# A change to a kernel

A Trainium2 kernel in raw Bass. Each change is traced through the code before it is run; then its result is given, and at the end why.

## The inputs

From the reference program:

~~~python
kernel_name = 'mk_flamingo_gated_d2_seqx_r8_19c38b'
~~~

The reference program's inputs, by name, type and shape:

~~~text
x: float32 [8, 128, 512]
ctx_4096: float32 [8, 128, 512]
mask_1x1xSxS2_ff0: float32 [1, 1, 128, 128]
g_xattn: float32 [2]
g_ffn: float32 [2]
L0_xattn_q_proj_w: float32 [4096, 512]
L0_xattn_k_proj_w: float32 [1024, 512]
L0_xattn_v_proj_w: float32 [1024, 512]
L0_xattn_o_proj_w: float32 [512, 4096]
L0_xattn_q_norm_w: float32 [128]
L0_xattn_k_norm_w: float32 [128]
L0_ffn_up: float32 [16, 32, 128]
L0_ffn_down: float32 [16, 128, 32]
L0_ffn_perm: int32 [512]
L1_xattn_Wt: float32 [128, 128]
L1_xattn_Wp: float32 [128, 128]
L1_xattn_Wg: float32 [128, 128]
L1_xattn_Wz: float32 [128, 16]
L1_xattn_gn_w: float32 [128]
L1_xattn_gn_b: float32 [128]
L1_ffn_gate_w: float32 [8, 512]
L1_ffn_gate_b: float32 [8]
L1_ffn_expert_w: float32 [8, 512, 512]
L1_ffn_expert_b: float32 [8, 512]
~~~

## The kernel

This version passes the check below. Parts that the changes do not touch are left out, as marked.

~~~python
from contextlib import ExitStack
import concourse.bass as bass
from concourse.bass import IndirectOffsetOnAxis
from concourse import mybir
F32 = mybir.dt.float32
F32R = mybir.dt.float32r
I32 = mybir.dt.int32
ALU = mybir.AluOpType
ACT = mybir.ActivationFunctionType
LN_EXP_SET = "natural_log_exp_and_others"
AX_X = mybir.AxisListType.X
P = 128
B = 8
HB = B // 2
D = 512
KT = D // P
T = B * P
HG = 4
G = 8
UNITS = G * B
E = 8
# ... lines 22 to 28 stand in the diff
RSTD, SHIFT, TOKEN = D, D + 1, D + 2
ORDER = (6, 7, 4, 5, 0, 1, 2, 3)
SLOTS = 6
NOWHERE = 1e9
# ... lines 33 to 36 left out
THIRDS = ((0, HB), (HB, HB + 2), (HB + 2, B))
def reached(eng, sem, value):
    if not (isinstance(value, int) and value <= 0):
        eng.wait_ge(sem, value)
def per_block(col, n):
    return col.unsqueeze(2).to_broadcast([P, col.shape[1], n])
def blocks(ap, k=HG):
    return ap.rearrange("p (k n) -> p k n", k=k)
def newton_rsqrt(eng, sem, count, half, seed, tmp, out, three_halves):
    eng.tensor_tensor(tmp, seed, seed, ALU.mult).then_inc(sem, 1)
    eng.wait_ge(sem, count + 1)
    eng.tensor_tensor(tmp, tmp, half, ALU.mult).then_inc(sem, 1)
    eng.wait_ge(sem, count + 2)
    eng.tensor_tensor(tmp, three_halves[:, 0:tmp.shape[1]], tmp, ALU.subtract).then_inc(sem, 1)
    eng.wait_ge(sem, count + 3)
    return eng.tensor_tensor(out, seed, tmp, ALU.mult)
def layernorm_stats(dve, s, b, step, count):
    dve.bn_stats(s.bn[:, b, :], s.x[:, b, :]).then_inc(step, 1)
    dve.wait_ge(step, count + 1)
    return dve.bn_aggr(s.mv[:, b, :], s.bn[:, b, :])
def updates_with_stats(dve, s, update, updated, bn_done, mv_done, xval_done, groups):
    for lo, hi in groups:
        for i in range(lo, hi + 2):
            if i < hi:
                update(i).then_inc(updated, 1)
            if lo + 1 <= i <= hi:
                dve.wait_ge(updated, i)
                dve.bn_stats(s.bn[:, i - 1, :], s.x[:, i - 1, :]).then_inc(bn_done, 1)
            if i >= lo + 2:
                dve.wait_ge(bn_done, i - 1)
                dve.bn_aggr(s.mv[:, i - 2, :], s.bn[:, i - 2, :]).then_inc(mv_done, 1)
        layernorm_var(dve, s, mv_done, hi, slice(lo, hi)).then_inc(xval_done, 1)
def negated_shift(dve, s, cols, rstd, shift):
    return dve.scalar_tensor_tensor(out=shift[:, cols], in0=s.mv[:, cols, 0], scalar=-1.0, in1=rstd[:, cols],
                                    op0=ALU.mult, op1=ALU.mult)
def layernorm_var(dve, s, step, count, cols):
    dve.wait_ge(step, count)
    return dve.tensor_scalar(s.xval[:, cols], s.mv[:, cols, 1], EPS, 0.5, ALU.add, ALU.mult)
# ... lines 75 to 77 left out
    def sb(self, name, shape, dt=F32):
        return self.ctx.enter_context(self.nc.sbuf_tensor(name, shape, dt))
    def sem(self, name):
        self.sems.append(self.nc.alloc_semaphore(name))
        return self.sems[-1]
# ... lines 83 to 85 left out
def project_kv(nc, d, s):
    with ExitStack() as ctx:
# ... lines 88 to 93 left out
        junk = m.sb("kv_junk", [P, D])
# ... lines 95 to 100 left out
        ss = m.sb("k_ss", [P, 2, HG])
        lnss = m.sb("k_lnss", [P, 2, HG])
        seed = m.sb("k_seed", [P, 2, HG])
        val = m.sb("k_val", [P, 2, HG])
        tmp = m.sb("k_tmp", [P, 2, HG])
        rstd = m.sb("k_rstd", [P, 2, HG])
# ... lines 107 to 124 left out
        sumsq_done, ln_done, seed_done = m.sem("k_sumsq"), m.sem("k_ln"), m.sem("k_seeded")
        newton, rstd_done = m.sem("k_newton"), m.sem("k_rstd_done")
# ... lines 127 to 139 left out
        stage = ExitStack()
        block = stage.enter_context(nc.Block())
        @block.sync
        def _(sp):
            for kt in range(KT):
                sp.dma_start(ctx_raw[:, kt, 0:HALF], d.ctxT[:, kt, 0:HALF]).then_inc(first_ld[kt], 16)
                sp.dma_start(w_raw[:, 0, kt, :], d.kv_w[0][:, kt, :]).then_inc(first_ld[kt], 16)
            sp.dma_start(ctx_raw[:, :, HALF:T], d.ctxT[:, :, HALF:T]).then_inc(ctx_ld, 16)
# ... lines 148 to 156 left out
            for i in range(NU):
# ... lines 158 to 163 left out
                if i < NK:
                    sp.wait_ge(kT_copied, i + 1)
                    sp.dma_start(d.kT_scr[4 * w:4 * w + 4, :, b * P:(b + 1) * P].rearrange("g d t -> d g t"),
                                 blocks(kT_st[:, i % 2, :])).then_inc(kT_stored[i % 2], 16)
                else:
                    sp.wait_ge(v_copied, i - NK + 1)
                    sp.dma_start(d.v_scr[4 * (w - 2):4 * (w - 2) + 4, :, b, :].rearrange("g t d -> t g d"),
                                 blocks(v_st[:, i % 2, :])).then_inc(v_stored[i % 2], 16)
                if i == 3 * B + 2:
# ... lines 173 to 177 left out
                    sp.dma_start(s.mask[:, :], d.mask).then_inc(first_ld[2], 16)
# ... lines 179 to 182 left out
        def _(act):
            for kt in range(KT):
                act.wait_ge(first_ld[kt], 32)
                act.activation(ctx_hi[:, kt, 0:HALF], ctx_raw[:, kt, 0:HALF], ACT.Copy).then_inc(ctx_hi_done, 1)
            act.wait_ge(ctx_ld, 16)
            for kt in range(KT):
                act.activation(ctx_hi[:, kt, HALF:T], ctx_raw[:, kt, HALF:T], ACT.Copy).then_inc(ctx_hi_done, 1)
# ... lines 190 to 192 left out
            for i in range(NU):
                if i < NK:
# ... lines 195 to 202 left out
                    last.then_inc(sumsq_done, 1)
                    act.wait_ge(sumsq_done, i + 1)
                    act.activation(lnss[:, i % 2, :], ss[:, i % 2, :], ACT.Ln, bias=s.eps[:, 0:1], scale=1.0 / P)\
                        .then_inc(ln_done, 1)
                    act.wait_ge(ln_done, i + 1)
                    act.activation(seed[:, i % 2, :], lnss[:, i % 2, :], ACT.Exp, scale=-0.5).then_inc(seed_done, 1)
                else:
# ... lines 210 to 213 left out
                    act.activation(v_st[:, i % 2, :], kv_ps[i % 3][:, :], ACT.Copy).then_inc(v_copied, 1)
                if i == NK - 1:
                    act.wait_ge(xval_done, 1)
                    act.activation(xtmp[:, :], xval[:, :], ACT.Ln, scale=2.0).then_inc(xln_ln, 1)
                    act.wait_ge(xln_ln, 1)
                    act.activation(xseed[:, :], xtmp[:, :], ACT.Exp, scale=-0.5).then_inc(xseed_done, 1)
# ... lines 220 to 225 left out
        def _(pool):
            pool.memset(s.c15[:, :], 1.5).then_inc(s.c15_set, 1)
            pool.wait_ge(s.c15_set, 1)
            for i in range(NK):
                pool.wait_ge(sumsq_done, i + 1)
                reached(pool, rstd_done, i)
                pool.tensor_scalar(val[:, i % 2, :], ss[:, i % 2, :], 0.5 / P, 0.5 * EPS, ALU.mult, ALU.add)\
                    .then_inc(newton, 1)
                pool.wait_ge(seed_done, i + 1)
                pool.wait_ge(newton, 4 * i + 1)
                reached(pool, k_scaled, i - 1)
                newton_rsqrt(pool, newton, 4 * i + 1, val[:, i % 2, :], seed[:, i % 2, :], tmp[:, i % 2, :],
                             rstd[:, i % 2, :], s.c15).then_inc(rstd_done, 1)
# ... lines 239 to 242 left out
        def _(dve):
            dve.memset(s.eps[:, :], EPS).then_inc(s.eps_set, 1)
# ... lines 245 to 268 left out
            for i in range(NU):
                w, b = divmod(i, B)
                if i < NK:
                    dve.wait_ge(rstd_done, i + 1)
                    dve.wait_ge(kv_done, i + 1)
                    reached(dve, kT_done, i - 1)
                    dve.tensor_tensor(blocks(k_sb[:, i % 2, :]), blocks(kv_ps[i % 3][:, :]),
                                      per_block(rstd[:, i % 2, :], P), ALU.mult).then_inc(k_scaled, 1)
# ... lines 277 to 292 left out
                if i == HB + B:
                    dve.wait_ge(stats_step, 2 * B)
                    dve.tensor_scalar(xval[:, :], mv[:, :, 1], EPS, 0.5, ALU.add, ALU.mult).then_inc(xval_done, 1)
# ... lines 296 to 308 left out
        def _(pe):
            for i in range(NU):
# ... lines 311 to 316 left out
                tok = slice(b * P, (b + 1) * P)
                for kt in range(KT):
# ... lines 319 to 322 left out
                    hi, lo = w_hi[:, w % 2, kt, :], w_lo[:, w % 2, kt, :]
                    pe.matmul(kv_ps[i % 3][:, :], ctx_hi[:, kt, tok], hi, start=(kt == 0), stop=False)
                    pe.matmul(kv_ps[i % 3][:, :], ctx_lo[:, kt, tok], hi, start=False, stop=False)
                    last = pe.matmul(kv_ps[i % 3][:, :], ctx_hi[:, kt, tok], lo, start=False, stop=(kt == KT - 1))
                last.then_inc(kv_done, 1)
                if 2 <= i < NK + 2:
# ... lines 329 to 333 left out
                    for h in range(HG):
                        last = pe.transpose(kT_ps[n % 2][:, h * P:(h + 1) * P], k_sb[:, n % 2, h * P:(h + 1) * P],
                                            s.ident[:, :])
                    last.then_inc(kT_done, 1)
                if XT0 <= i < XT0 + B:
# ... lines 339 to 341 left out
                    for kt in range(KT):
                        last = pe.transpose(xT_ps[n % 2][:, kt * P:(kt + 1) * P], xln[:, n % 2, kt * P:(kt + 1) * P],
                                            s.ident[:, :])
                    last.then_inc(xT_done, 1)
        stage.close()
        m.clear_sems()
def attention(nc, d, s, block):
    with ExitStack() as ctx:
        m = Mem(nc, ctx)
        wq_raw, wo_raw = s.w_raw[:, 0, :, :], s.w_raw[:, 1, :, :]
        odd_hi, odd_lo = s.at("odd_hi", [P, 2, KT, D], 80, F32R), s.at("odd_lo", [P, 2, KT, D], 96, F32R)
        mv, xln2 = s.mv, s.hid
        wq_hi, wo_hi = [[w[:, i, :, :] for w in (s.w_hi, odd_hi)] for i in range(2)]
        wq_lo, wo_lo = [[w[:, i, :, :] for w in (s.w_lo, odd_lo)] for i in range(2)]
# ... lines 356 to 380 stand in the diff
        v_ld = [m.sem(f"v_ld{i}") for i in range(2)]
        wq_hi_done, wo_hi_done = m.sem("wq_hi_done"), m.sem("wo_hi_done")
        wq_lo_done, wo_lo_done = m.sem("wq_lo_done"), m.sem("wo_lo_done")
        x_step, xval_done = m.sem("x1_step"), s.xval2_done
# ... lines 385 to 395 stand in the diff
        pv_done, oT_hi_done, oT_lo_done = m.sem("pv_done"), m.sem("oT_hi_done"), m.sem("oT_lo_done")
        o_done, acc_done = m.sem("o_done"), m.sem("acc_done")
        s.stage_sems = m.sems
        s.q_done, s.o_done, s.acc_done, s.pT_lo_done, s.oT_lo_done = q_done, o_done, acc_done, pT_lo_done, oT_lo_done
        xT_ps, z_ps = [s.ps[i] for i in (0, 1, 4, 5)], [s.ps[i] for i in (0, 3, 0, 1)]
# ... lines 401 to 410 stand in the diff
            for b in range(2, B):
                step(-1, 1, b)
            for b in range(B):
                step(0, 0, b)
            with eng.Fori(0, (G - 2) // 2) as r:
                for b in range(B):
                    step(2 * r + 1, 1, b)
                for b in range(B):
                    step(2 * r + 2, 0, b)
            for b in range(B):
# ... lines 421 to 426 stand in the diff
                def v_half(c):
                    reached(sp, v_hi_done, 8 * g - 4 + 4 * c)
                    reached(sp, v_lo_done, 8 * g - 4 + 4 * c)
                    sp.dma_start(v_raw[:, 4 * c:4 * c + 4, :], d.v_scr[g, :, 4 * c:4 * c + 4, :])\
                        .then_inc(v_ld[c], 16)
                def kT_half(c):
# ... lines 433 to 456 stand in the diff
                sp.dma_start(dst, src).then_inc(s.gate_ld, 16)
            fill(0)
            sp.wait_ge(s.exp_b_split, 2)
            sp.dma_start(d.exp_b2[0], s.exp_b_hi[:, :].bitcast(F32)).then_inc(s.exp_b_stored, 16)
            sp.dma_start(d.exp_b2[1], s.exp_b_lo[:, :].bitcast(F32)).then_inc(s.exp_b_stored, 16)
            sp.wait_ge(q_done, 8 * G - 8)
            sp.wait_ge(o_done, 8 * G - 8)
            sp.dma_start(s.ctx_nat[:, :, :], d.ctx).then_inc(s.ctx_nat_ld, 16)
        @block.scalar
        def _(act):
            act.wait_ge(qeps_set, 1)
            def oT_split(u, b, g, odd):
                act.wait_ge(pv_done, u + 1)
                reached(act, o_done, u)
                act.activation(oT_hi[:, :], oT_ps[:, :], ACT.Copy).then_inc(oT_hi_done, 1)
            def exps(u, b, g, odd):
                act.wait_ge(max_done, u + 1)
                for h in range(HG):
                    last = act.activation(p_sb[:, b % 2, h * P:(h + 1) * P], p_sb[:, b % 2, h * P:(h + 1) * P],
                                          ACT.Exp, bias=nmax[:, b % 2, h:h + 1],
# ... lines 477 to 485 stand in the diff
                act.activation(pT_hi[:, :], pT_ps[:, :], ACT.Copy).then_inc(pT_hi_done, 1)
            def wq_split(kt):
                def stage(u, b, g, odd):
                    if b or (isinstance(g, int) and g == 0):
                        return
                    act.wait_ge(wq_ld, 16 * g)
                    reached(act, q_done, 8 * g - 8)
                    act.activation(wq_hi[odd][:, kt, :], wq_raw[:, kt, :], ACT.Copy).then_inc(wq_hi_done, 1)
                return stage
            def wo_split(h):
                def stage(u, b, g, odd):
                    if b:
                        return
                    reached(act, wo_ld, 16 * g)
                    reached(act, o_done, 8 * g - 8)
                    act.activation(wo_hi[odd][:, h, :], wo_raw[:, h, :], ACT.Copy).then_inc(wo_hi_done, 1)
                return stage
            def v_split(u, b, g, odd):
# ... lines 504 to 521 stand in the diff
                    act.activation(s.exp_b_hi[:, :], s.exp_b[:, :], ACT.Copy).then_inc(s.exp_b_split, 1)
            def seed_ln2(u, b, g, odd):
                if after(u, b, g, HB - 1):
                    act.wait_ge(xval_done, 1)
                    act.activation(s.xtmp[:, 0:HB], s.xval[:, 0:HB], ACT.Ln, scale=2.0).then_inc(xln_ln, 1)
                    act.wait_ge(xln_ln, 1)
                    act.activation(s.xseed[:, 0:HB], s.xtmp[:, 0:HB], ACT.Exp, scale=-0.5).then_inc(xseed_done, 1)
            def copy_xT(u, b, g, odd):
                if after(u, b, g, HB - 1):
                    act.wait_ge(s.exp_b_stored, 32)
                    for n in (0, 1, 2):
                        act.wait_ge(xT_done, n + 1)
                        act.activation(s.xT2[:, :, n * P:(n + 1) * P], blocks(xT_ps[n][:, :]), ACT.Copy)\
                            .then_inc(xT_copied[1], 1)
            def copy_z(*bs):
                for n in bs:
                    act.wait_ge(s.z_done, n + 1)
                    act.activation(s.z[:, n, :], z_ps[n][:, :], ACT.Copy).then_inc(s.z_copied[1], 1)
            def copy_z01(u, b, g, odd):
                if after(u, b, g, B - 2):
                    copy_z(0, 1)
# ... lines 543 to 551 stand in the diff
                pool.wait_ge(v_hi_done, u + 1)
                pool.tensor_tensor(v_lo[:, b % 4, :], v_raw[:, b, :], v_hi[:, b % 4, :].bitcast(F32), ALU.subtract)\
                    .then_inc(v_lo_done, 1)
            def normalize(u, b, g, odd):
                pool.wait_ge(rsum_done, u + 1)
                pool.tensor_tensor(blocks(p_sb[:, b % 2, :]), blocks(p_sb[:, b % 2, :]),
                                   per_block(rsum[:, b % 2, :], P), ALU.mult).then_inc(p_done, 1)
            def wq_split(kt):
                def stage(u, b, g, odd):
                    if b or (isinstance(g, int) and g == 0):
                        return
                    pool.wait_ge(wq_hi_done, 4 * g - 3 + kt)
                    pool.tensor_tensor(wq_lo[odd][:, kt, :], wq_raw[:, kt, :], wq_hi[odd][:, kt, :].bitcast(F32),
                                       ALU.subtract).then_inc(wq_lo_done, 1)
                return stage
            def wo_split(h):
                def stage(u, b, g, odd):
                    if b:
                        return
                    pool.wait_ge(wo_hi_done, 4 * g + h + 1)
                    pool.tensor_tensor(wo_lo[odd][:, h, :], wo_raw[:, h, :], wo_hi[odd][:, h, :].bitcast(F32),
# ... lines 573 to 584 stand in the diff
            def rstd_ln2(u, b, g, odd):
                if after(u, b, g, HB - 1):
                    pool.wait_ge(xseed_done, 1)
                    newton_rsqrt(pool, xnewton, 0, s.xval[:, 0:HB], s.xseed[:, 0:HB], s.xtmp[:, 0:HB],
                                 s.xrstd[:, 0:HB], s.c15).then_inc(xrstd_done, 1)
                    pool.wait_ge(xrstd_done, 1)
                    pool.wait_ge(q_done, 8 * G - 8)
# ... lines 592 to 599 stand in the diff
            dve.memset(s.ones[:, :], 1.0).then_inc(s.ones_set, 1)
            dve.memset(s.gate_c[:, :, :], 0.0).then_inc(s.ones_set, 1)
            dve.memset(s.zero[:, :], 0.0).then_inc(s.ones_set, 1)
            dve.wait_ge(s.ones_set, 3)
# ... lines 604 to 609 stand in the diff
                dve.wait_ge(oT_hi_done, u + 1)
# ... lines 611 to 633 stand in the diff
                dve.reciprocal(rsum[:, b % 2, :], psum_[:, b % 2, :]).then_inc(rsum_done, 1)
            def pT_split(u, b, g, odd):
                dve.wait_ge(pT_hi_done, u + 1)
                dve.tensor_tensor(pT_lo[:, :], pT_ps[:, :], pT_hi[:, :].bitcast(F32), ALU.subtract)\
                    .then_inc(pT_lo_done, 1)
            def accumulate(u, b, g, odd):
                dve.wait_ge(o_done, u + 1)
                reached(dve, acc_done, u)
                dve.scalar_tensor_tensor(out=s.x[:, b, :], in0=o_ps[b % 2][:, :], scalar=s.tgates[:, 0:1],
                                         in1=s.x[:, b, :], op0=ALU.mult, op1=ALU.add).then_inc(acc_done, 1)
            def x_stats(u, b, g, odd):
                if isinstance(g, int) and g == G - 1:
                    dve.wait_ge(acc_done, u + 1)
                    layernorm_stats(dve, s, b, x_step, 2 * b).then_inc(x_step, 1)
                    if b % HB == HB - 1:
                        layernorm_var(dve, s, x_step, 2 * (b + 1), slice(b + 1 - HB, b + 1)).then_inc(xval_done, 1)
            def split_bias(u, b, g, odd):
                if isinstance(g, int) and g == 0 and b == B - 1:
# ... lines 652 to 654 left out
            def copy_xT(u, b, g, odd):
                if after(u, b, g, HB - 1):
                    dve.wait_ge(s.exp_b_stored, 32)
                    for n in (3,):
                        dve.wait_ge(xT_done, n + 1)
                        dve.tensor_copy(s.xT2[:, :, n * P:(n + 1) * P], blocks(xT_ps[n][:, :])).then_inc(xT_copied[0], 1)
            def normalise_ln2(u, b, g, odd):
                if after(u, b, g, HB - 1):
                    dve.wait_ge(xrstd_done, 1)
                    dve.wait_ge(q_done, 8 * G - 8)
                    dve.wait_ge(o_done, 8 * G - 8)
# ... lines 666 to 701 stand in the diff
                for h in range(HG):
                    last = pe.transpose(pT_ps[:, h * P:(h + 1) * P], p_sb[:, b % 2, h * P:(h + 1) * P],
                                        s.ident[:, :])
                last.then_inc(pT_done, 1)
            def o_proj(u, b, g, odd):
# ... lines 707 to 710 left out
                for h in range(HG):
# ... lines 712 to 716 left out
                    last = pe.matmul(o_ps[b % 2][:, :], oh, wo_lo[odd][:, h, :], start=False, stop=(h == HG - 1))
                last.then_inc(o_done, 1)
            def values(u, b, g, odd):
                pe.wait_ge(pT_lo_done, u + 1)
                pe.wait_ge(v_lo_done, u + 1)
                if isinstance(u, int) and u == 0:
                    pe.wait_ge(mT_copied, 1)
                reached(pe, oT_lo_done, u)
                pe.matmul(oT_ps[:, :], v_hi[:, b % 4, :], pT_hi[:, :], start=True, stop=False)
                pe.matmul(oT_ps[:, :], v_lo[:, b % 4, :], pT_hi[:, :], start=False, stop=False)
                pe.matmul(oT_ps[:, :], v_hi[:, b % 4, :], pT_lo[:, :], start=False, stop=True).then_inc(pv_done, 1)
# ... lines 728 to 735 stand in the diff
                        for kt in range(KT):
                            last = pe.transpose(xT_ps[n][:, kt * P:(kt + 1) * P], xln2[:, n, kt * P:(kt + 1) * P],
                                                s.ident[:, :])
                        last.then_inc(xT_done, 1)
            def z_product(n):
                pe.matmul(z_ps[n][:, :], s.mT[:, :], s.ctx_nat[:, n, :], start=True, stop=True).then_inc(s.z_done, 1)
# ... lines 742 to 748 stand in the diff
            def z2(u, b, g, odd):
                if after(u, b, g, B - 1):
                    pe.wait_ge(xT_copied[1], 1)
                    z_product(2)
            def z3(u, b, g, odd):
                if after(u, b, g, B - 1):
                    pe.wait_ge(xT_copied[1], 2)
# ... lines 756 to 763 stand in the diff
        mv, xval, xseed, xtmp, xrstd = s.mv, s.xval, s.xseed, s.xtmp, s.xrstd
        xshift = m.sb("xshift2", [P, B])
        hid, xln2 = s.hid, s.hid
        xT, yU, xg, yT = s.xT2, s.yU, s.xg, s.yT
# ... lines 768 to 775 left out
        newton, xrstd_done, xshift_done = s.xnewton2, s.xrstd2_done, m.sem("xshift2_done")
# ... lines 777 to 800 left out
        xT_ps, z_ps = [s.ps[i] for i in (0, 1, 4, 5)], {4: s.ps[6], 5: s.ps[7], 6: s.ps[2], 7: s.ps[3]}
        up_ps = [s.pairs[i] for i in (3, 1, 2)]
        yT_ps, g_ps = s.ps[0:2], s.ps[6:8]
        y_ps, p_ps, sm_ps = [s.ps[i] for i in (0, 2, 3)], [s.ps[i] for i in (4, 5, 0, 2)], s.ps[1]
        att_ps = s.ps[6]
        PACKS = 3 * KT
        H1 = slice(HB, B)
        ZA, ZD = (4, 5), (6, 7)
        def pack(k):
            if k < KT:
                return k, slice(0, HALF)
# ... lines 812 to 820 left out
        def _(sp):
            for c in range(2):
                for pair in range(2):
                    if c == 0:
                        sp.wait_ge(xT_copied[1], 2 + pair)
                        reached(sp, xT_copied[0], pair)
                    else:
                        sp.wait_ge(xT_copied[1], 4 + pair)
                        sp.wait_ge(xT_copied[0], 2 + pair)
# ... lines 830 to 842 left out
        def _(act):
            def copy_z(b):
                act.wait_ge(z_done, b + 1)
                act.activation(s.z[:, b, :], z_ps[b][:, :], ACT.Copy).then_inc(z_copied[1], 1)
            copy_z(4)
            act.wait_ge(xval_done, 2)
            act.activation(xtmp[:, H1], xval[:, H1], ACT.Ln, scale=2.0).then_inc(xln_ln, 1)
            act.wait_ge(xln_ln, 2)
            act.activation(xseed[:, H1], xtmp[:, H1], ACT.Exp, scale=-0.5).then_inc(xseed_done, 1)
            def normalise2(b):
                act.activation(xln2[:, b, :], s.x[:, b, :], ACT.Identity, bias=xshift[:, b:b + 1],
                               scale=xrstd[:, b:b + 1]).then_inc(xln_done[2], 1)
            def copy_xT(b):
# ... lines 856 to 858 left out
            def copy_g(b):
                act.wait_ge(g_done, b + 1)
                act.activation(s.g[:, b, :], g_ps[b % 2][:, :], ACT.Copy).then_inc(g_copied, 1)
            def seed3(c):
# ... lines 863 to 865 left out
                act.activation(xln3[:, cols], mv[:, cols, 1], ACT.Ln, bias=s.eps[:, 0:1]).then_inc(xln3_ln, 1)
                act.wait_ge(xln3_ln, c + 1)
                act.activation(xseed[:, cols], xln3[:, cols], ACT.Exp, scale=-0.5).then_inc(xseed3_done, 1)
            def normalise3(c):
                act.wait_ge(xshift3_done, c + 1)
                for b in range(*THIRDS[c]):
                    reached(act, p_done, b - HB + 1)
                    act.activation(xln[:, b % HB, :], s.x[:, b, :], ACT.Identity, bias=xshift[:, b:b + 1],
                                   scale=xrstd[:, b:b + 1]).then_inc(xln3_done, 1)
# ... lines 875 to 881 left out
            for k in range(PACKS):
                toks = pack(k)[1]
# ... lines 884 to 889 left out
            def centre(*bs):
                act.wait_ge(col_step, 3)
                for b in bs:
                    act.activation(s.z[:, b, :], s.z[:, b, :], ACT.Identity, bias=s.nmean[:, b:b + 1]).then_inc(centred, 1)
# ... lines 894 to 908 left out
            act.activation(yln[:, :], yvar[:, :], ACT.Ln, bias=s.eps[:, 0:1]).then_inc(yln_done, 1)
            act.wait_ge(yln_done, 1)
            act.activation(yseed[:, :], yln[:, :], ACT.Exp, scale=-0.5).then_inc(yseed_done, 1)
        @block.gpsimd
        def _(pool):
            def scale_ctx(bs):
                for b in bs:
                    pool.tensor_scalar(ctx_res[:, b, :], s.ctx_nat[:, b, :], s.tgates[:, 1:2], s.tb[:, 0:1],
                                       ALU.mult, ALU.add).then_inc(ctx_scaled, 1)
            def scatter(c, jt):
                lo, hi = THIRDS[c]
                pool.wait_ge(yT_copied, c * KT + jt + 1)
                pool.indirect_dma_start(out=d.yT_scr[c],
                                        out_offset=IndirectOffsetOnAxis(ap=s.perm_col[:, jt:jt + 1], axis=0),
                                        in_=yT[:, jt, lo * P:hi * P], in_offset=None).then_inc(scattered[c], 16)
            def rstd3(c):
# ... lines 925 to 927 left out
                newton_rsqrt(pool, newton3, 3 * c, xval[:, cols], xseed[:, cols], xtmp[:, cols], xrstd[:, cols],
                             s.c15).then_inc(xrstd3_done, 1)
# ... lines 930 to 932 left out
            def add_ctx(*bs):
                for b in bs:
                    pool.wait_ge(ctx_scaled, b + 1)
                    pool.wait_ge(x_done, b + 1)
                    pool.tensor_tensor(ctx_res[:, b, :], s.x[:, b, :], ctx_res[:, b, :], ALU.add).then_inc(res_done, 1)
# ... lines 938 to 965 left out
        def _(dve):
# ... lines 967 to 972 left out
            def copy_xT(b):
                dve.wait_ge(xT_done, b + 1)
                dve.tensor_copy(xT[:, :, b * P:(b + 1) * P], blocks(xT_ps[b % 4][:, :])).then_inc(xT_copied[0], 1)
# ... lines 976 to 994 left out
            for k in range(PACKS):
                jt, toks = pack(k)
# ... lines 997 to 1007 left out
            def product(b):
# ... lines 1009 to 1011 left out
                dve.tensor_tensor_reduce(out=prod[:, b % 2, :], in0=p_ps[b % 4][:, :], in1=s.g[:, b, :],
                                         scale=1.0, scalar=0.0, op0=ALU.mult, op1=ALU.add,
                                         accum_out=row[:, b:b + 1]).then_inc(row_done, 1)
# ... lines 1015 to 1056 left out
        def _(pe):
# ... lines 1058 to 1096 left out
            for k in range(PACKS + 1):
                if k < PACKS:
                    jt, toks = pack(k)
# ... lines 1100 to 1108 left out
                if k:
                    n = k - 1
                    jt, toks = pack(n)
# ... lines 1112 to 1148 left out
def experts(nc, d, s, block):
    with ExitStack() as ctx:
# ... lines 1151 to 1168 left out
        newton, xrstd_done, xshift_done = m.sem("newton4"), m.sem("xrstd4_done"), m.sem("xshift4_done")
# ... lines 1170 to 1187 left out
        def run(stages):
            last = max(-ahead for _, ahead in stages)
            first = max(ahead for _, ahead in stages)
            for i in range(-first, TILES + last):
                for stage, ahead in stages:
                    if 0 <= i + ahead < TILES:
                        stage(i + ahead)
        @block.sync
        def _(sp):
# ... lines 1197 to 1215 left out
        def _(act):
            def seed(c):
# ... lines 1218 to 1249 left out
            def normalise(t):
# ... lines 1251 to 1253 left out
                act.activation(xn[:, t % 2, :], xs[:, slot, 0:D], ACT.Identity, bias=xs[:, slot, SHIFT:SHIFT + 1],
                               scale=xs[:, slot, RSTD:RSTD + 1]).then_inc(xn_done, 1)
# ... lines 1256 to 1264 left out
        def _(pool):
            def rstd(c):
# ... lines 1267 to 1292 left out
        def _(dve):
# ... lines 1294 to 1436 left out
        def _(pe):
# ... lines 1438 to 1533 left out
    d.ident, d.qw, d.kw, d.mask = a["ident"], a["q_norm"], a["k_norm"], a["mask"]
    d.g_xattn, d.g_ffn = a["g_xattn"].to_broadcast([P, 2]), a["g_ffn"].to_broadcast([P, 2])
    d.wq, d.wo = a["wq_l"], a["wo_l"]
# ... lines 1537 to 1559 left out
        s.ps = [s.pairs[i // 2][:, i % 2, :] for i in range(8)]
        m.sb("arena", [P, ARENA // 4])
        arena = nc.sbuf_base - ARENA
        s.at = lambda name, shape, kb, dt=F32: nc.alloc_sbuf_tensor_at(name, shape, dt, offset=arena + 1024 * kb)
        s.x = s.at("x_sb", [P, B, D], 0)
        s.xT_hi, s.xT_lo = s.at("xT_hi", [P, KT, T], 16, F32R), s.at("xT_lo", [P, KT, T], 32, F32R)
# ... lines 1566 to 1574 left out
        s.ident = m.sb("ident_sb", [P, P])
        s.gates, s.tgates = m.sb("gates", [P, 4]), m.sb("tgates", [P, 4])
        s.eps, s.eps_set = m.sb("eps", [P, 1]), m.sem("eps_set")
        s.c15, s.c15_set = m.sb("three_halves", [P, B]), m.sem("three_halves_set")
# ... lines 1579 to 1591 left out
        s.ones, s.steps, s.fold = m.sb("ones", [P, P]), m.sb("steps", [P, EXTRA]), m.sb("fold", [P, E])
# ... lines 1593 to 1597 left out
        s.filled, s.ones_set, s.exp_b_ld = m.sem("filled"), m.sem("ones_set"), m.sem("exp_b_ld")
# ... lines 1599 to 1678 left out
~~~

## The check

Each version is built for the chip and then run in the instruction-level simulator with its race detector on. The run must end, and the outputs must be finite and agree with the reference within bounds. A version can fail by a data race, a semaphore race, a deadlock, NaN or inf, wrong values, a read of memory that it has not written, or a refusal by the build. The simulator fills memory that was never written with NaN and refuses most reads of bytes that still belong to an earlier tile.

## Change 1, to the kernel above

~~~diff
--- before.py
+++ after.py
@@ -22,7 +22,9 @@
 FH = 16
 FD = D // FH
 HALF = 512
+ROWS = 32
 EPS = 1e-5
+QAHEAD = 6
 EXTRA = B - 1
 TILES = E + EXTRA
 ROW = D + 4
@@ -356,25 +358,27 @@
         kT, v_raw, mask = s.kT, s.v_raw, s.mask
         v_hi = m.sb("v_hi", [P, 4, P], F32R)
         v_lo = m.sb("v_lo", [P, 4, P], F32R)
-        junk = m.sb("q_junk", [P, D])
-        q_sb = m.sb("q_sb", [P, 2, D])
-        qT_sb = m.sb("qT_sb", [P, 2, D])
+        sq = s.at("q_sq", [P, HG, HALF], 118)
+        qT_sb = m.sb("qT_sb", [P, 2, HG, HALF])
+        same = m.sb("same_row", [P, ROWS])
+        picked = m.sb("picked", [P, 2 * HB, ROWS])
         p_sb = m.sb("p_sb", [P, 2, D])
         pT_hi = m.sb("pT_hi", [P, D], F32R)
         pT_lo = m.sb("pT_lo", [P, D], F32R)
         oT_hi = m.sb("oT_hi", [P, D], F32R)
         oT_lo = m.sb("oT_lo", [P, D], F32R)
-        ss = m.sb("q_ss", [P, 2, HG])
-        lnss = m.sb("q_lnss", [P, 2, HG])
-        seed = m.sb("q_seed", [P, 2, HG])
-        val = m.sb("q_val", [P, 2, HG])
-        tmp = m.sb("q_tmp", [P, 2, HG])
-        rstd = m.sb("q_rstd", [P, 2, HG])
+        ss = m.sb("q_ss", [P, 2, HG * HB])
+        lnss = m.sb("q_lnss", [P, 2, HG * HB])
+        seed = m.sb("q_seed", [P, 2, HG * HB])
+        val = m.sb("q_val", [P, 2, HG * HB])
+        tmp = m.sb("q_tmp", [P, 2, HG * HB])
+        rstd = m.sb("q_rstd", [P, 2, HG * HB])
         nmax = m.sb("nmax", [P, 2, HG])
         psum_ = m.sb("prob_sum", [P, 2, HG])
         rsum = m.sb("rsum", [P, 2, HG])
         qeps = m.sb("qeps", [P, 1])
-        qeps_set = m.sem("qeps_set")
+        three_halves = m.sb("three_halves_q", [P, HG * HB])
+        qeps_set, three_halves_set = m.sem("qeps_set"), m.sem("three_halves_q_set")
         mT_done, mT_copied = m.sem("mT_done"), s.mT_copied
         wq_ld, wo_ld = m.sem("wq_ld"), m.sem("wo_ld")
         kT_ld = [m.sem(f"kT_ld{i}") for i in range(2)]
@@ -385,11 +389,12 @@
         xln_ln, xseed_done, xnewton, xrstd_done = s.xln2_ln, s.xseed2_done, s.xnewton2, s.xrstd2_done
         xln_done, xT_done, xT_copied = s.xln2_done, s.xT2_done, s.xT2_copied
         v_hi_done, v_lo_done = m.sem("v_hi_done"), m.sem("v_lo_done")
-        q_done, q_scaled = m.sem("q_done"), m.sem("q_scaled")
+        q_done, squared = m.sem("q_done"), m.sem("q_squared")
+        ss_done, same_done, picked_done = m.sem("ss_done"), m.sem("same_row_done"), m.sem("ss_picked")
         sumsq_done, ln_done, seed_done = m.sem("q_sumsq"), m.sem("q_ln"), m.sem("q_seeded")
         newton, rstd_done = m.sem("q_newton"), m.sem("q_rstd_done")
         half_done = m.sem("q_half_done")
-        qT_done, qT_copied = m.sem("qT_done"), m.sem("qT_copied")
+        qT_copied = m.sem("qT_copied")
         s_done, masked, max_done = m.sem("s_done"), m.sem("masked"), m.sem("max_done")
         exp_done, rsum_done, p_done = m.sem("exp_done"), m.sem("rsum_done"), m.sem("p_done")
         pT_done, pT_hi_done, pT_lo_done = m.sem("pT_done"), m.sem("pT_hi_done"), m.sem("pT_lo_done")
@@ -401,10 +406,11 @@
         def after(u, b, g, last):
             return isinstance(g, int) and g == G - 1 and b == last
         q_ps, o_ps = s.ps[0:2], s.ps[2:4]
-        qT_ps, s_ps, pT_ps, oT_ps = s.ps[4], s.ps[5], s.ps[6], s.ps[7]
-        def run(eng, stages):
+        ss_ps, s_ps, pT_ps, oT_ps = s.ps[4], s.ps[5], s.ps[6], s.ps[7]
+        def run(eng, stages, last_stages):
             def step(g, odd, b):
-                for stage, ahead in stages:
+                last = isinstance(g, int) and 8 * g + b >= UNITS - QAHEAD
+                for stage, ahead in last_stages if last else stages:
                     u = 8 * g + b + ahead
                     if not isinstance(u, int) or 0 <= u < UNITS:
                         stage(u, (b + ahead) % B, g + (b + ahead) // B, (odd + (b + ahead) // B) % 2)
@@ -421,6 +427,8 @@
                 step(G - 1, 1, b)
             for b in range(4):
                 step(G, 0, b)
+        def unit_of(b):
+            return b // HB, b % HB, slice(b // HB * HALF, (b // HB + 1) * HALF)
         @block.sync
         def _(sp):
             def loads(g):
@@ -433,24 +441,29 @@
                     reached(sp, s_done, 8 * g - 4 + 4 * c)
                     sp.dma_start(kT[:, c * HALF:(c + 1) * HALF], d.kT_scr[g, :, c * HALF:(c + 1) * HALF])\
                         .then_inc(kT_ld[c], 16)
-                reached(sp, wq_lo_done, 4 * g - 4)
-                sp.dma_start(wq_raw[:, :, :], d.wq[g, :, :, :]).then_inc(wq_ld, 16)
                 reached(sp, wo_lo_done, 4 * g)
                 sp.dma_start(wo_raw[:, :, :], d.wo[g, :, :, :]).then_inc(wo_ld, 16)
-                if isinstance(g, int):
+                if isinstance(g, int) and g == 1:
                     sp.dma_start(s.exp_b[:, :], d.exp_b).then_inc(s.exp_b_ld, 16)
                 v_half(0)
                 kT_half(0)
+                if not (isinstance(g, int) and g == G - 1):
+                    load_wq(g + 1)
                 fill(g)
                 v_half(1)
                 kT_half(1)
+            def load_wq(g):
+                reached(sp, wq_lo_done, 4 * g - 4)
+                sp.dma_start(wq_raw[:, :, :], d.wq[g, :, :, :]).then_inc(wq_ld, 16)
             def fill(e):
                 sp.dma_start(d.sorted_x[e].rearrange("(p k) n -> p (k n)", p=P), d.empty).then_inc(s.filled, 16)
+            load_wq(1)
             for q in range(2):
                 sp.wait_ge(s.v_stored[q], 16 * B)
             loads(1)
-            with sp.Fori(2, G) as g:
+            with sp.Fori(2, G - 1) as g:
                 loads(g)
+            loads(G - 1)
             for dst, src in ((s.gate_w[:, :, :], d.gate_w), (s.gate_b[:, :], d.gate_b), (s.eid[:, :], d.eid),
                              (s.rows_before[:, :], d.rows_before), (s.upto[:, :, :], d.upto), (s.base[:, :], d.base),
                              (s.extra_row[:, :], d.extra_row), (s.token[:, :], d.token), (s.fold[:, :], d.fold)):
@@ -477,9 +490,13 @@
                                           accum_out=psum_[:, b % 2, h:h + 1])
                 last.then_inc(exp_done, 1)
             def qT_copy(u, b, g, odd):
-                act.wait_ge(qT_done, u + 1)
-                reached(act, s_done, u - 1)
-                act.activation(qT_sb[:, b % 2, :], qT_ps[:, :], ACT.Copy).then_inc(qT_copied, 1)
+                c, h, _ = unit_of(b)
+                act.wait_ge(q_done, u + 1)
+                reached(act, s_done, u - h - 4)
+                act.activation(qT_sb[:, c, h, :], q_ps[b % 2][:, :], ACT.Copy).then_inc(qT_copied, 1)
+            def square(u, b, g, odd):
+                reached(act, ss_done, 4 * g + b // 2 - 1)
+                act.activation(sq[:, b % HG, :], q_ps[b % 2][:, :], ACT.Square).then_inc(squared, 1)
             def pT_split(u, b, g, odd):
                 act.wait_ge(pT_done, u + 1)
                 reached(act, pv_done, u)
@@ -504,18 +521,15 @@
                 reached(act, v_ld[b // 4], 16 * g)
                 reached(act, pv_done, u - 3)
                 act.activation(v_hi[:, b % 4, :], v_raw[:, b, :], ACT.Copy).then_inc(v_hi_done, 1)
-            def q_stats(u, b, g, odd):
-                act.wait_ge(q_done, u + 1)
-                reached(act, half_done, u - 1)
-                reached(act, sumsq_done, u)
-                for h in range(HG):
-                    last = act.activation(junk[:, h * P:(h + 1) * P], q_ps[b % 2][:, h * P:(h + 1) * P],
-                                          ACT.Square, accum_out=ss[:, b % 2, h:h + 1])
-                last.then_inc(sumsq_done, 1)
-                act.wait_ge(sumsq_done, u + 1)
-                act.activation(lnss[:, b % 2, :], ss[:, b % 2, :], ACT.Ln, bias=qeps[:, 0:1]).then_inc(ln_done, 1)
-                act.wait_ge(ln_done, u + 1)
-                act.activation(seed[:, b % 2, :], lnss[:, b % 2, :], ACT.Exp, scale=-0.5).then_inc(seed_done, 1)
+            def q_seed(u, b, g, odd):
+                c, h, _ = unit_of(b)
+                if h < HG - 1:
+                    return
+                act.wait_ge(sumsq_done, 4 * g + 2 * c + 2)
+                reached(act, rstd_done, 2 * g + c - 1)
+                act.activation(lnss[:, c, :], ss[:, c, :], ACT.Ln, bias=qeps[:, 0:1]).then_inc(ln_done, 1)
+                act.wait_ge(ln_done, 2 * g + c + 1)
+                act.activation(seed[:, c, :], lnss[:, c, :], ACT.Exp, scale=-0.5).then_inc(seed_done, 1)
             def split_bias(u, b, g, odd):
                 if isinstance(g, int) and g == 0 and b == B - 2:
                     act.wait_ge(s.exp_b_ld, 16)
@@ -543,9 +557,11 @@
             def copy_z23(u, b, g, odd):
                 if after(u, b, g, B - 1):
                     copy_z(2, 3)
-            run(act, [(oT_split, -2), (exps, 0), (copy_z01, 0), (qT_copy, 1), (pT_split, -1), (copy_xT, -4), (copy_z23, -2),
-                      (v_split, 2), (q_stats, 2), (seed_ln2, -3), (split_bias, 0)]
-                + [(wq_split(kt), 7 - kt) for kt in range(KT)] + [(wo_split(h), 4 - h) for h in range(HG)])
+            weights = [(wq_split(kt), 10 - kt) for kt in range(KT)] + [(wo_split(h), 4 - h) for h in range(HG)]
+            run(act, [(oT_split, -2), (qT_copy, 5), (square, 5)] + weights
+                + [(exps, 0), (q_seed, 4), (pT_split, -1), (v_split, 2), (split_bias, 0)],
+                [(oT_split, -2), (qT_copy, 5), (square, 5), (pT_split, -1), (v_split, 2), (exps, 0), (q_seed, 4), (copy_z01, 0),
+                 (copy_xT, -4), (copy_z23, -2), (seed_ln2, -3)])
         @block.gpsimd
         def _(pool):
             def v_split(u, b, g, odd):
@@ -573,12 +589,15 @@
                                        ALU.subtract).then_inc(wo_lo_done, 1)
                 return stage
             def q_rstd(u, b, g, odd):
-                pool.wait_ge(half_done, u + 1)
-                pool.wait_ge(seed_done, u + 1)
-                reached(pool, rstd_done, u)
-                reached(pool, q_scaled, u - 1)
-                newton_rsqrt(pool, newton, 3 * u, val[:, b % 2, :], seed[:, b % 2, :], tmp[:, b % 2, :],
-                             rstd[:, b % 2, :], s.c15).then_inc(rstd_done, 1)
+                c, h, _ = unit_of(b)
+                if h < HG - 1:
+                    return
+                pool.wait_ge(half_done, 2 * g + c + 1)
+                pool.wait_ge(seed_done, 2 * g + c + 1)
+                reached(pool, rstd_done, 2 * g + c)
+                reached(pool, masked, u - 7)
+                newton_rsqrt(pool, newton, 3 * (2 * g + c), val[:, c, :], seed[:, c, :], tmp[:, c, :],
+                             rstd[:, c, :], three_halves).then_inc(rstd_done, 1)
             def normalise_x(n):
                 pool.tensor_scalar(xln2[:, n, :], s.x[:, n, :], mv[:, n, 0:1], s.xrstd[:, n:n + 1],
                                    ALU.subtract, ALU.mult).then_inc(xln_done[0], 1)
@@ -592,8 +611,11 @@
                     pool.wait_ge(o_done, 8 * G - 8)
                     for n in (0, 1):
                         normalise_x(n)
-            run(pool, [(v_split, 2), (normalize, 0), (q_rstd, 2), (rstd_ln2, -3)]
-                + [(wq_split(kt), 7 - kt) for kt in range(KT)] + [(wo_split(h), 4 - h) for h in range(HG)])
+            pool.memset(three_halves[:, :], 1.5).then_inc(three_halves_set, 1)
+            pool.wait_ge(three_halves_set, 1)
+            weights = [(wq_split(kt), 10 - kt) for kt in range(KT)] + [(wo_split(h), 4 - h) for h in range(HG)]
+            run(pool, weights + [(q_rstd, 4), (v_split, 2), (normalize, 0)],
+                [(v_split, 2), (normalize, 0), (q_rstd, 4), (rstd_ln2, -3)])
         @block.vector
         def _(dve):
             dve.memset(qeps[:, :], P * EPS).then_inc(qeps_set, 1)
@@ -604,6 +626,9 @@
             dve.tensor_copy(s.ones_r[:, :], s.ones[:, :]).then_inc(s.ones_set, 1)
             for k in range(EXTRA):
                 dve.memset(s.steps[:, k:k + 1], float(P * (k + 1))).then_inc(s.ones_set, 1)
+            dve.tensor_reduce(same[:, :], s.ident[:, :].rearrange("p (q t) -> p t q", t=ROWS), axis=AX_X, op=ALU.add)\
+                .then_inc(same_done, 1)
+            dve.wait_ge(same_done, 1)
             dve.wait_ge(mT_done, 1)
             dve.tensor_copy(s.mT[:, :], oT_ps[:, 0:P]).then_inc(mT_copied, 1)
             def oT_split(u, b, g, odd):
@@ -611,23 +636,40 @@
                 dve.tensor_tensor(oT_lo[:, :], oT_ps[:, :], oT_hi[:, :].bitcast(F32), ALU.subtract)\
                     .then_inc(oT_lo_done, 1)
             def mask_max(u, b, g, odd):
+                c, bb, _ = unit_of(b)
                 dve.wait_ge(s_done, u + 1)
+                if bb == 0:
+                    dve.wait_ge(rstd_done, 2 * g + c + 1)
                 reached(dve, pT_done, u - 1)
-                dve.tensor_tensor(blocks(p_sb[:, b % 2, :]), blocks(s_ps[:, :]),
-                                  mask[:, :].unsqueeze(1).to_broadcast([P, HG, P]), ALU.add).then_inc(masked, 1)
+                for h in range(HG):
+                    cols = slice(h * P, (h + 1) * P)
+                    last = dve.scalar_tensor_tensor(out=p_sb[:, b % 2, cols], in0=s_ps[:, cols],
+                                                    scalar=rstd[:, c, h * HB + bb:h * HB + bb + 1], in1=mask[:, :],
+                                                    op0=ALU.mult, op1=ALU.add)
+                last.then_inc(masked, 1)
                 dve.wait_ge(masked, u + 1)
                 dve.tensor_reduce(nmax[:, b % 2, :], blocks(p_sb[:, b % 2, :]), axis=AX_X, op=ALU.max,
                                   negate=True).then_inc(max_done, 1)
+            def pick_sums(u, b, g, odd):
+                c, h, _ = unit_of(b)
+                if h % 2 == 0:
+                    return
+                pair = 4 * g + b // 2
+                dve.wait_ge(ss_done, pair + 1)
+                reached(dve, sumsq_done, pair)
+                dve.tensor_tensor(picked[:, :, :], blocks(ss_ps[:, 0:2 * HB * ROWS], 2 * HB),
+                                  same[:, :].unsqueeze(1).to_broadcast([P, 2 * HB, ROWS]), ALU.mult).then_inc(picked_done, 1)
+                dve.wait_ge(picked_done, pair + 1)
+                reached(dve, ln_done, 2 * g + c - 1)
+                dve.tensor_reduce(ss[:, c, (h - 1) * HB:(h + 1) * HB], picked[:, :, :], axis=AX_X, op=ALU.add)\
+                    .then_inc(sumsq_done, 1)
             def q_half(u, b, g, odd):
-                dve.wait_ge(sumsq_done, u + 1)
-                reached(dve, rstd_done, u - 1)
-                dve.tensor_scalar(val[:, b % 2, :], ss[:, b % 2, :], 0.5, 0.5 * P * EPS, ALU.mult, ALU.add)\
-                    .then_inc(half_done, 1)
-            def q_scale(u, b, g, odd):
-                dve.wait_ge(rstd_done, u + 1)
-                reached(dve, qT_done, u - 1)
-                dve.tensor_tensor(blocks(q_sb[:, b % 2, :]), blocks(q_ps[b % 2][:, :]),
-                                  per_block(rstd[:, b % 2, :], P), ALU.mult).then_inc(q_scaled, 1)
+                c, h, _ = unit_of(b)
+                if h < HG - 1:
+                    return
+                dve.wait_ge(sumsq_done, 4 * g + 2 * c + 2)
+                reached(dve, rstd_done, 2 * g + c - 1)
+                dve.tensor_scalar(val[:, c, :], ss[:, c, :], 0.5, 0.5 * P * EPS, ALU.mult, ALU.add).then_inc(half_done, 1)
             def p_recip(u, b, g, odd):
                 dve.wait_ge(exp_done, u + 1)
                 reached(dve, p_done, u - 1)
@@ -666,36 +708,47 @@
                     for n in (2, 3):
                         dve.tensor_scalar(xln2[:, n, :], s.x[:, n, :], mv[:, n, 0:1], s.xrstd[:, n:n + 1],
                                           ALU.subtract, ALU.mult).then_inc(xln_done[1], 1)
-            run(dve, [(oT_split, -2), (mask_max, 0), (normalise_ln2, -4), (q_scale, 1), (p_recip, 0), (pT_split, -1), (q_half, 2),
-                      (accumulate, -2), (copy_xT, -4), (x_stats, -2), (split_bias, 0)])
+            run(dve, [(oT_split, -2), (mask_max, 0), (pick_sums, 4), (q_half, 4), (p_recip, 0), (pT_split, -1),
+                      (accumulate, -2), (x_stats, -2), (split_bias, 0)],
+                [(oT_split, -2), (mask_max, 0), (normalise_ln2, -4), (pT_split, -1), (pick_sums, 4), (q_half, 4),
+                 (p_recip, 0), (accumulate, -2), (copy_xT, -4), (x_stats, -2)])
         @block.tensor
         def _(pe):
             def scores(u, b, g, odd):
-                pe.wait_ge(qT_copied, u + 1)
-                if b % 4 == 0:
-                    reached(pe, kT_ld[b // 4], 16 * g)
+                c, bb, _ = unit_of(b)
+                pe.wait_ge(qT_copied, u - bb + HG)
+                if bb == 0:
+                    reached(pe, kT_ld[c], 16 * g)
                 reached(pe, masked, u)
                 for h in range(HG):
-                    last = pe.matmul(s_ps[:, h * P:(h + 1) * P], qT_sb[:, b % 2, h * P:(h + 1) * P],
+                    last = pe.matmul(s_ps[:, h * P:(h + 1) * P], qT_sb[:, c, h, bb * P:(bb + 1) * P],
                                      kT[:, b * P:(b + 1) * P], start=True, stop=True)
                 last.then_inc(s_done, 1)
             def q_proj(u, b, g, odd):
-                reached(pe, q_scaled, u - 1)
+                c, h, toks = unit_of(b)
+                reached(pe, qT_copied, u - 1)
+                reached(pe, squared, u - 1)
+                head = slice(h * P, (h + 1) * P)
                 for kt in range(KT):
                     if b == 0 and not (isinstance(g, int) and g == 0):
                         pe.wait_ge(wq_lo_done, 4 * g - 3 + kt)
-                    xh, xl = s.xT_hi[:, kt, b * P:(b + 1) * P], s.xT_lo[:, kt, b * P:(b + 1) * P]
-                    pe.matmul(q_ps[b % 2][:, :], xh, wq_hi[odd][:, kt, :], start=(kt == 0), stop=False)
-                    pe.matmul(q_ps[b % 2][:, :], xl, wq_hi[odd][:, kt, :], start=False, stop=False)
-                    last = pe.matmul(q_ps[b % 2][:, :], xh, wq_lo[odd][:, kt, :], start=False, stop=(kt == KT - 1))
+                    hi, lo = wq_hi[odd][:, kt, head], wq_lo[odd][:, kt, head]
+                    xh, xl = s.xT_hi[:, kt, toks], s.xT_lo[:, kt, toks]
+                    pe.matmul(q_ps[b % 2][:, :], hi, xh, start=(kt == 0), stop=False)
+                    pe.matmul(q_ps[b % 2][:, :], hi, xl, start=False, stop=False)
+                    last = pe.matmul(q_ps[b % 2][:, :], lo, xh, start=False, stop=(kt == KT - 1))
                 last.then_inc(q_done, 1)
-            def q_transpose(u, b, g, odd):
-                pe.wait_ge(q_scaled, u + 1)
-                reached(pe, qT_copied, u)
-                for h in range(HG):
-                    last = pe.transpose(qT_ps[:, h * P:(h + 1) * P], q_sb[:, b % 2, h * P:(h + 1) * P],
-                                        s.ident[:, :])
-                last.then_inc(qT_done, 1)
+            def sum_squares(u, b, g, odd):
+                if b % 2 == 0:
+                    return
+                pe.wait_ge(squared, u + 1)
+                pe.wait_ge(s.ones_set, 1)
+                reached(pe, picked_done, 4 * g + b // 2)
+                pair = sq[:, b % HG - 1:b % HG + 1, :].rearrange("p h (b q t) -> p h b q t", q=P // ROWS, t=ROWS)
+                for q in range(P // ROWS):
+                    last = pe.matmul(ss_ps[q * ROWS:(q + 1) * ROWS, 0:2 * HB * ROWS], s.ones[:, 0:ROWS], pair[:, :, :, q, :],
+                                     start=True, stop=True)
+                last.then_inc(ss_done, 1)
             def p_transpose(u, b, g, odd):
                 pe.wait_ge(p_done, u + 1)
                 reached(pe, pT_lo_done, u)
@@ -728,8 +781,9 @@
             def transpose_x(u, b, g, odd):
                 if after(u, b, g, HB - 1):
                     pe.wait_ge(s.z_copied[1], 1)
-                    pe.wait_ge(q_scaled, UNITS)
+                    pe.wait_ge(squared, UNITS)
                     pe.wait_ge(qT_copied, UNITS)
+                    pe.wait_ge(picked_done, UNITS // 2)
                     pe.wait_ge(masked, UNITS)
                     for n in range(HB):
                         pe.wait_ge(xln_done[n // 2], n % 2 + 1)
@@ -742,7 +796,8 @@
             def z01(u, b, g, odd):
                 if after(u, b, g, B - 2):
                     pe.wait_ge(s.ctx_nat_ld, 16)
-                    pe.wait_ge(q_scaled, u + 1)
+                    pe.wait_ge(squared, UNITS)
+                    pe.wait_ge(qT_copied, UNITS)
                     pe.wait_ge(acc_done, u - 2)
                     z_product(0)
                     z_product(1)
@@ -756,8 +811,9 @@
                     z_product(3)
             pe.wait_ge(s.mid_ld, 16 * 10)
             pe.matmul(oT_ps[:, 0:P], s.wt[:, :], s.wzT[:, :], start=True, stop=True).then_inc(mT_done, 1)
-            run(pe, [(scores, 0), (q_proj, 2), (z01, 0), (q_transpose, 1), (p_transpose, -1), (z2, -1), (o_proj, -2),
-                     (transpose_x, -4), (values, -1), (z3, -1)])
+            run(pe, [(scores, 0), (sum_squares, 4), (q_proj, 6), (p_transpose, -1), (o_proj, -2), (values, -1)],
+                [(scores, 0), (sum_squares, 4), (z01, 0), (p_transpose, -1), (z2, -1), (o_proj, -2),
+                 (transpose_x, -4), (values, -1), (z3, -1)])
 def middle(nc, d, s, block):
     with ExitStack() as ctx:
         m = Mem(nc, ctx)
~~~

### Trace

Step 1. The diff, in order.
- Constants: ROWS = 32, QAHEAD = 6.
- Tiles: `junk` and `q_sb` go. `sq` is placed at arena offset 118 KB. `qT_sb` becomes [P, 2, HG, HALF]. `same`, `picked` and `three_halves` are new. The statistics tiles widen to 16 columns per half.
- Semaphores: `q_scaled` and `qT_done` go. `squared`, `ss_done`, `same_done`, `picked_done` and `three_halves_set` come.
- Bank 4 becomes `ss_ps`. `run` takes a second list, used when `g` is an int and 8g+b >= 58.
- sync: `load_wq` is split out. `load_wq(1)` runs at the start and `loads(g)` calls `load_wq(g + 1)` except at g = 7. The Fori shortens to (2, G - 1).
- scalar: `qT_copy` and `square` at 5 ahead, `q_seed` at 4, `wq_split(kt)` at `10 - kt` instead of `7 - kt`.
- gpsimd: `q_rstd` once per half-group, the same `10 - kt`.
- vector: `same` is built, `mask_max` scales by `rstd`, `pick_sums` is added, `q_half` runs per half.
- tensor: `q_proj` gives q transposed at 6 ahead, `sum_squares` is added, and the waits of `z01` and `transpose_x` change.

Step 2. Reuse of `q_ps[b % 2]`. The projection of unit u waits for `qT_copied` u-1 and `squared` u-1, so both readers of unit u-2 have ended. The copy waits for `q_done` u+1, and `square` follows it on ACT with that wait already met. Both tests are exact.

Step 3. Is `qT_sb` overwritten while it is still read? Unit u = 8g+4c+h writes row (c, h), last read by the scores of units 8g-8+4c to 8g-8+4c+3. The required count is s_done >= 8g+4c-4, which is `u - h - 4`. Scores wait for `u - bb + HG` copies, all four heads of the half. This closes.

Step 4. `sq` has four slots. Unit u belongs to pair n = 4g + b//2, and its slot was last read by pair n-2. `reached(act, ss_done, 4 * g + b // 2 - 1)` means n-1 pairs are done, enough. `sum_squares` of pair n waits for `picked_done` n before writing bank 4, and `picked` is reused after `sumsq_done` n. The matmul writes 32 partitions at 0/32/64/96 and 256 fp32 columns, 1 KiB in one bank, and the moving operand is [P, 2, 4, 32], also 256 elements. Each quadrant has its own single start/stop group. The shapes are legal. What shares the arena at 118 KB is left out.

Step 5. Values. Output partition p = 32q+t' receives, in column (h, b, t), the sum for token 32q+t. `same[p, t]` sums `ident[p, 32q+t]` over q, so it is 1 only where t = p mod 32. The masked reduction picks token p for each (h, b). Index h*HB+b agrees with `rstd[:, c, h * HB + bb]`. The mask is added after scaling, as before.

Step 6. The statistics chain. `rstd` half c is rewritten after `masked` reaches u-7 with u = 8g+4c+3, that is 8g+4c-4: all units of the previous use. `mask_max` waits for `rstd_done` at bb = 0, and later bb follow on the same engine with the count already reached. `ss_done` for units 8g+4c+2 and +3 comes at step 8g+4c-1, one step before the scores that need `rstd`. No cycle appears here. `s.ones_set` >= 1 on PE is met by the DVE memset that writes `ones`.

Step 7. Prologue for the new distances. The first step is (-1, b=2), index -6, and `q_proj` at 6 ahead meets unit 0 there. `wq_split(0)` at 10 ahead is active where (b+10)%8 = 0, so b = 6, with group g+2: at step -2 this is group 1. It waits for wq_ld 16, supplied by the early `load_wq(1)`. kt=1 falls at b=7 with g+2, kt=2 at b=0 with g+1, kt=3 at b=1 with g+1. Group 1's projection starts at step 2, so the splits precede it. The start closes.

Step 8. A middle trip. For group g, kt=0 runs at step 8g-10 and waits for q_done 8g-8, whose last projection was issued at step 8g-15. `load_wq(g)` is issued in `loads(g-1)` after waits such as s_done 8g-12, met by step 8g-13. No stall follows for groups with a load.

Step 9. The last trip of the Fori. It runs r = 0, 1, 2, so its groups are 1 to 6, and group 7 is traced with Python integers. The guard in `run` is `if not isinstance(u, int) or 0 <= u < UNITS`: within the Fori u is a register expression, so nothing filters it. Which stage reaches past 63? The last loop step is index 55. The old largest distance of 7 gave 62. The new `q_proj` gives 61. `wq_split(0)` gives, at r = 2, step (6, b=6): 54+10 = 64. `wq_split(1)` gives 55+9 = 64. Both are group 2r+4 = 8.

Step 10. Does the stage itself skip group 8? Its test is `if b or (isinstance(g, int) and g == 0): return`. Here b is 0 and g is an expression, so it continues to `act.wait_ge(wq_ld, 16 * g)`, a wait for 128. The list switch does not help, because `last` also requires an integer g.

Step 11. Count the increments of `wq_ld`: `load_wq(1)`, then `load_wq(2)` from `loads(1)`, then 3 to 7 from the Fori over g = 2 to 6. `loads(7)` is excluded by `g == G - 1`. Seven loads give 112. No other printed line raises `wq_ld`, and it is local to this stage. The wait for 128 can never be met.

Step 12. Could the loop bounds be read otherwise? In the passing code, sync used `loads(1)` plus `Fori(2, G)`, and group 7 needed 16*7 = 112; with an exclusive end that is exactly seven loads. The same reading makes `Fori(0, 3)` three trips. On GpSimd, group 8 asks for wq_hi_done 4*8-3 = 29, while groups 1 to 7 give 28. That queue sticks as well.

Step 13. What stops. At step 54 ACT has run `oT_split`, `qT_copy` and `square`, then waits for ever before `exps` of unit 54. DVE lacks `exp_done`, PE soon lacks `p_done`, and the kernel cannot end.

Step 14. Other places. SBUF grows by roughly 8 KB; the total cannot be formed from the printed lines. The `z01` and `transpose_x` waits on `squared` and `qT_copied` at UNITS = 64 and `picked_done` at 32 match the totals. No printed ordering hole was found ahead of step 54. The certain fault is the unfiltered group 8 split: the forecast is a hang on ACT waiting for wq_ld 128 with only 112 coming.

Verdict before the run: it deadlocks (chance of passing: 3 in 100).

### Result

The version deadlocked.

~~~text
DeadlockException: Deadlock detected!
simulate(): machine quiescent with 6 timeline(s) still parked — deadlock:
  The program has branches, so an instruction said to be still to come may never run.
  Core 0: ACT is stuck at I-7909 (FusedRegOps, just before kernel.py:510): wq_ld (Sem138) is 112 and must be >= 128. Everything found on this core that adds to it has run; SP I-1616 (DMACopy, kernel.py:457) is the last in program order.
  Core 0: SP is stuck at I-1645 (DMACopy, kernel.py:442): s_done (Sem163) is 55 and must be >= 56. PE I-4292 (Matmult, kernel.py:724) adds 1 on each pass of its loop, and PE is stuck in that loop at I-5139; 23 more instructions would add to it.
  Core 0: PL is stuck at I-2854 (TensorTensor, kernel.py:580): wq_hi_done (Sem144) is 28 and must be >= 29. ACT I-1893 (Activation, kernel.py:510) adds 1 on each pass of its loop, and ACT is stuck in that loop at I-7909; 7 more instructions would add to it.
  Core 0: PE is stuck at I-5139 (EventSemaphore, just before kernel.py:778): pT_lo_done (Sem171) is 53 and must be >= 54. DVE I-3178 (TensorTensor, kernel.py:679) adds 1 on each pass of its loop, and DVE is stuck in that loop at I-3557; 24 more instructions would add to it.
  Core 0: DVE is stuck at I-3557 (EventSemaphore, just before kernel.py:676): exp_done (Sem166) is 54 and must be >= 55. ACT I-1900 (Activation, kernel.py:488) adds 1 on each pass of its loop, and ACT is stuck in that loop at I-7909; 23 more instructions would add to it.
~~~

## Trying a fix

Steps 9 to 11 found this fault: ACT's `wq_ld` 112 against 128 is the group 8 split, and step 12 gives PL's `wq_hi_done` 28 against 29. A repair must cap both engines' distances at 8, still splitting before `q_proj` at 6 ahead.

~~~diff
--- before.py
+++ after.py
@@ -558,5 +558,5 @@
                 if after(u, b, g, B - 1):
                     copy_z(2, 3)
-            weights = [(wq_split(kt), 10 - kt) for kt in range(KT)] + [(wo_split(h), 4 - h) for h in range(HG)]
+            weights = [(wq_split(kt), min(10 - kt, 8)) for kt in range(KT)] + [(wo_split(h), 4 - h) for h in range(HG)]
             run(act, [(oT_split, -2), (qT_copy, 5), (square, 5)] + weights
                 + [(exps, 0), (q_seed, 4), (pT_split, -1), (v_split, 2), (split_bias, 0)],
@@ -614,5 +614,5 @@
             pool.memset(three_halves[:, :], 1.5).then_inc(three_halves_set, 1)
             pool.wait_ge(three_halves_set, 1)
-            weights = [(wq_split(kt), 10 - kt) for kt in range(KT)] + [(wo_split(h), 4 - h) for h in range(HG)]
+            weights = [(wq_split(kt), min(10 - kt, 8)) for kt in range(KT)] + [(wo_split(h), 4 - h) for h in range(HG)]
             run(pool, weights + [(q_rstd, 4), (v_split, 2), (normalize, 0)],
                 [(v_split, 2), (normalize, 0), (q_rstd, 4), (rstd_ln2, -3)])
~~~

The distances become 8, 8, 8 and 7. Loop step 55 then reaches at most unit 63, and group 7 is split at steps 48 and 49, before its projection at step 50. Splits keep the order of kt, so the counts on PE and Pool still fit. The integer steps drop unit 64. The remaining risk is the tail after step 54, which has not run: bank reuse in `z01` and `transpose_x`, and arena overlaps in left-out lines. Chance of passing: 82 in 100.

The patched version passed the check.

The run confirms that the patch cures the fault, and that the tail after step 54, with `z01` and `transpose_x`, passes in the simulator; the patched version was not run on a chip. Neither hunk was tested alone. It gives up two steps of lead for `wq_split(0)` and one for `wq_split(1)`. "must cap both engines' distances at 8" is too strong: a repair needs only to keep group 8's splits from being issued.

## Why change 1 failed

`run` drops stages beyond the last unit with `if not isinstance(u, int) or 0 <= u < UNITS`, which filters only Python integers. Inside `eng.Fori(0, (G - 2) // 2)` the group is a register expression, so nothing is filtered there. The passing kernel was protected by its largest distance: 55 + 7 = 62. The impossible wait is in the program, so a chip would hang too (not run).

The trace in hindsight. The forecast was right and the cause is the real one; steps 9 to 11 decided it. Step 13 is false in "PE soon lacks `p_done`": PE is parked on `pT_lo_done`, because at step 54 ACT's `pT_split` for unit 53 stands behind the stuck split, and DVE's stands behind `p_recip`, which is parked on `exp_done`. The result settles step 12's reading of the loop bounds. Step 4 left the arena neighbours of `sq` open and step 14 formed no SBUF total, as those lines are left out; the patched version keeps both and passed.

To carry over. When a software-pipeline stage is moved further ahead, add its new distance to the last index of the runtime loop: a bounds guard that works only on Python integers filters nothing there, so compare the result with the unit count and with the increments supplied.
